# Start-up and attention rescheduling in the hand-synchronised macaron kernel: weight splits moved to GpSimd, first gate products issued early, per-block attention ends

A Trainium2 kernel in raw Bass, reviewed for correctness before it was run.

## The reference

~~~python
import numpy as np
import jax
import jax.numpy as jnp
def _softmax(x, axis=-1):
    return jax.nn.softmax(x, axis=axis)
def _gelu(x):
    return jax.nn.gelu(x, approximate=True)
def _silu(x):
    return jax.nn.silu(x)
def _sigmoid(x):
    return jax.nn.sigmoid(x)
def _layernorm(x, axis=-1, eps=1e-05):
    m = jnp.mean(x, axis=axis, keepdims=True)
    v = jnp.var(x, axis=axis, keepdims=True)
    return (x - m) / jnp.sqrt(v + eps)
def _scatter_add(tgt, idx, src, axis=0):
    return tgt.at[idx].add(src)
def _segment_sum(src, seg, n):
    return jax.ops.segment_sum(src, seg, n)
kernel_name = 'mk_macaron_d1_jaxref_r8_c6a4de'
def setup_inputs(seed: int=0):
    np.random.seed(seed)
    _w = jnp.asarray
    def _L0_attn_setup():
        import jax, jax.numpy as jnp
        import numpy as np
        EPS = 1e-05
        NUM_HEADS = 16
        def _linear_attention(x, Wq, Wk, Wv, Wo, bo):
            B, L, E = x.shape
            H = NUM_HEADS
            D = E // H
            q = (x @ Wq.T).reshape(B, L, H, D)
            k = (x @ Wk.T).reshape(B, L, H, D)
            v = (x @ Wv.T).reshape(B, L, H, D)
            phi_q = jax.nn.elu(q) + 1.0
            phi_k = jax.nn.elu(k) + 1.0
            pq = jnp.moveaxis(phi_q, 1, 0)
            pk = jnp.moveaxis(phi_k, 1, 0)
            vt = jnp.moveaxis(v, 1, 0)
            S0 = jnp.zeros((B, H, D, D), x.dtype)
            z0 = jnp.zeros((B, H, D), x.dtype)
            def step(carry, inp):
                S, z = carry
                pq_t, pk_t, v_t = inp
                S = S + pk_t[..., :, None] * v_t[..., None, :]
                z = z + pk_t
                num = jnp.einsum('bhd,bhde->bhe', pq_t, S)
                den = jnp.sum(pq_t * z, axis=-1, keepdims=True) + EPS
                return ((S, z), num / den)
            (_, _), out = jax.lax.scan(step, (S0, z0), (pq, pk, vt))
            out = jnp.moveaxis(out, 0, 1).reshape(B, L, E)
            return out @ Wo.T + bo
        key = jax.random.key(seed)
        ks = jax.random.split(key, 6)
        B, L, E = (4, 512, 128)
        s = 1.0 / np.sqrt(E)
        return {'x': jax.random.normal(ks[0], (B, L, E), jnp.float32), 'Wq': jax.random.normal(ks[1], (E, E), jnp.float32) * s, 'Wk': jax.random.normal(ks[2], (E, E), jnp.float32) * s, 'Wv': jax.random.normal(ks[3], (E, E), jnp.float32) * s, 'Wo': jax.random.normal(ks[4], (E, E), jnp.float32) * s, 'bo': jnp.zeros((E,), jnp.float32)}
    _L0_attn_in = _L0_attn_setup()
    def _L0_ffn_setup():
        import jax, jax.numpy as jnp
        import numpy as np
        NUM_EXPERTS = 8
        HIDDEN = 128
        FFN = 512
        BATCH = 2
        SEQ = 256
        key = jax.random.key(seed)
        k_x, k_g, k_u, k_d = jax.random.split(key, 4)
        scale_in = 1.0 / np.sqrt(HIDDEN)
        scale_mid = 1.0 / np.sqrt(FFN)
        return {'hidden_states': jax.random.normal(k_x, (BATCH, SEQ, HIDDEN), dtype=jnp.float32), 'Wg': jax.random.normal(k_g, (NUM_EXPERTS, HIDDEN, FFN), dtype=jnp.float32) * scale_in, 'Wu': jax.random.normal(k_u, (NUM_EXPERTS, HIDDEN, FFN), dtype=jnp.float32) * scale_in, 'Wd': jax.random.normal(k_d, (NUM_EXPERTS, FFN, HIDDEN), dtype=jnp.float32) * scale_mid}
    _L0_ffn_in = _L0_ffn_setup()
    _d = {'L0_attn_x': _L0_attn_in['x'], 'L0_attn_Wq': _L0_attn_in['Wq'], 'L0_attn_Wk': _L0_attn_in['Wk'], 'L0_attn_Wv': _L0_attn_in['Wv'], 'L0_attn_Wo': _L0_attn_in['Wo'], 'L0_attn_bo': _L0_attn_in['bo'], 'L0_ffn_Wg': _L0_ffn_in['Wg'], 'L0_ffn_Wu': _L0_ffn_in['Wu'], 'L0_ffn_Wd': _L0_ffn_in['Wd']}
    _x0 = _d['L0_attn_x']
    _d['L0_attn_x'] = jax.random.normal(jax.random.fold_in(jax.random.key(seed), 1), (8, 1024, 128), dtype=_x0.dtype)
    del _x0
    return _d
def reference(L0_attn_x, L0_attn_Wq, L0_attn_Wk, L0_attn_Wv, L0_attn_Wo, L0_attn_bo, L0_ffn_Wg, L0_ffn_Wu, L0_ffn_Wd):
    def _L0_attn_ref(x, Wq, Wk, Wv, Wo, bo):
        import jax, jax.numpy as jnp
        import numpy as np
        EPS = 1e-05
        NUM_HEADS = 16
        def _linear_attention(x, Wq, Wk, Wv, Wo, bo):
            B, L, E = x.shape
            H = NUM_HEADS
            D = E // H
            q = (x @ Wq.T).reshape(B, L, H, D)
            k = (x @ Wk.T).reshape(B, L, H, D)
            v = (x @ Wv.T).reshape(B, L, H, D)
            phi_q = jax.nn.elu(q) + 1.0
            phi_k = jax.nn.elu(k) + 1.0
            pq = jnp.moveaxis(phi_q, 1, 0)
            pk = jnp.moveaxis(phi_k, 1, 0)
            vt = jnp.moveaxis(v, 1, 0)
            S0 = jnp.zeros((B, H, D, D), x.dtype)
            z0 = jnp.zeros((B, H, D), x.dtype)
            def step(carry, inp):
                S, z = carry
                pq_t, pk_t, v_t = inp
                S = S + pk_t[..., :, None] * v_t[..., None, :]
                z = z + pk_t
                num = jnp.einsum('bhd,bhde->bhe', pq_t, S)
                den = jnp.sum(pq_t * z, axis=-1, keepdims=True) + EPS
                return ((S, z), num / den)
            (_, _), out = jax.lax.scan(step, (S0, z0), (pq, pk, vt))
            out = jnp.moveaxis(out, 0, 1).reshape(B, L, E)
            return out @ Wo.T + bo
        return _linear_attention(x, Wq, Wk, Wv, Wo, bo)
    def _L0_ffn_ref(hidden_states, Wg, Wu, Wd):
        import jax, jax.numpy as jnp
        import numpy as np
        NUM_EXPERTS = 8
        HIDDEN = 128
        FFN = 512
        BATCH = 2
        SEQ = 256
        B, S, H = hidden_states.shape
        x = hidden_states.reshape(-1, H)
        def expert_step(acc, w):
            wg, wu, wd = w
            h = jax.nn.silu(x @ wg) * (x @ wu)
            return (acc + h @ wd, None)
        acc, _ = jax.lax.scan(expert_step, jnp.zeros_like(x), (Wg, Wu, Wd))
        return acc.reshape(B, S, H)
    x = L0_attn_x
    x = x + 0.5 * _L0_ffn_ref(_layernorm(x, axis=-1), L0_ffn_Wg, L0_ffn_Wu, L0_ffn_Wd)
    x = x + _L0_attn_ref(_layernorm(x, axis=-1), L0_attn_Wq, L0_attn_Wk, L0_attn_Wv, L0_attn_Wo, L0_attn_bo)
    x = x + 0.5 * _L0_ffn_ref(_layernorm(x, axis=-1), L0_ffn_Wg, L0_ffn_Wu, L0_ffn_Wd)
    return x
_drawn_inputs = setup_inputs
def setup_inputs(seed=0):
    import zlib
    import numpy as np
    out = dict(_drawn_inputs(seed))
    spreads = {'L0_attn_bo': (0.0, 0.1)}
    factors = {'L0_attn_Wq': 4.188}
    for name, (base, spread) in spreads.items():
        noise = np.random.default_rng([zlib.crc32(name.encode()), seed]).standard_normal(out[name].shape)
        drawn = base * np.exp(spread * noise) if base else spread * noise
        out[name] = jnp.asarray(drawn.astype(out[name].dtype))
    for name, factor in factors.items():
        out[name] = (out[name] * factor).astype(out[name].dtype)
    return out
~~~

## The kernel before

This version passed the check below.

~~~python
from contextlib import ExitStack
import concourse.bass as bass
from concourse import mybir
P = 128
F32 = mybir.dt.float32
F16 = mybir.dt.float16
I32 = mybir.dt.int32
ALU = mybir.AluOpType
ACT = mybir.ActivationFunctionType
AX = mybir.AxisListType
LN_EPS = 1e-5
ATT_EPS = 1e-5
HEADS = 16
W_EXP = 4
H_EXP = 2 * (7 + W_EXP + 1) - 15
LAG = 6
class Step:
    def __init__(self, engine, slot, signal, emit, after, inc=1):
        self.engine, self.slot, self.sem_name, self.emit = engine, slot, signal, emit
        self.use, self.value = None, None
        self.after, self.inc = [s for s in after if s is not None], inc
class Use:
    def __init__(self, start, end, index):
        self.start, self.end, self.index = start, end, index
        self.readers, self.before = [], None
    def free(self):
        return self.before.readers if self.before else []
class Ring:
    def __init__(self, n):
        self.uses = [[] for _ in range(n)]
    def take(self, start, length, fixed=False):
        while True:
            for index, uses in enumerate(self.uses):
                if all(u.end < start or u.start > start + length - 1 for u in uses):
                    use = Use(start, start + length - 1, index)
                    uses.append(use)
                    return use
            assert not fixed, "no buffer is free"
            start += 1
    def free_from(self, start, length):
        while any(u.end >= start and u.start < start + length for uses in self.uses for u in uses):
            start += 1
        return start
    def link(self):
        for uses in self.uses:
            uses.sort(key=lambda u: u.start)
            for a, b in zip(uses, uses[1:]):
                b.before = a
def macaron_program(nc, x_d, wq_d, wk_d, wv_d, wo_d, bo_d, wg_d, wu_d, wd_d, out_d):
    B, L, E = x_d.shape
    X, _, FF = wg_d.shape
    D = E // HEADS
    T = 512
    TT = T // P
    BB = L // T
    NB = B * BB
    SL = FF // P
    NC = X * SL
    assert E == P and BB == 2 and FF % P == 0 and L % T == 0
    order = [(1, 0), (1, 1), (1, 2)]
    for b in range(3, B):
        order += [(2, b - 3), (1, b)]
    order += [(2, b) for b in range(B - 3, B)]
    segs = [(f, b * BB + j) for f, b in order for j in range(BB)]
    seg_of = {fb: s for s, fb in enumerate(segs)}
    NU = len(segs) * NC
    ctx = ExitStack()
    with ctx:
        def sb(name, shape, dt=F32):
            return ctx.enter_context(nc.sbuf_tensor(name, shape, dt))
        wg_hi, wg_lo = sb("wg_hi", [P, NC * P], F16), sb("wg_lo", [P, NC * P], F16)
        wu_hi, wu_lo = sb("wu_hi", [P, NC * P], F16), sb("wu_lo", [P, NC * P], F16)
        wd_hi, wd_lo = sb("wd_hi", [P, NC * P], F16), sb("wd_lo", [P, NC * P], F16)
        x_tok = sb("x_tok", [P, NB * TT, E])
        n_raw = NC * P
        NKV = 3
        names = [("k_act", L), ("k_lin", L), ("q_act", L), ("q_lin", L), ("v_T", L), ("rden", L), ("num", L),
                 ("k_rep", 3 * L), ("q_rep", 3 * L), ("kv", NKV * L)]
        arena = sb("arena", [P, max(3 * n_raw, sum(n for _, n in names))])
        raw = {w: arena[:, i * n_raw:(i + 1) * n_raw] for i, w in enumerate(("g", "u", "d"))}
        part, at = {}, 0
        for name, n in names:
            part[name] = arena[:, at:at + n]
            at += n
        silu_sb = sb("silu_sb", [P, 3, T])
        NH = 2
        h_sb = sb("h_sb", [P, NH, 2, T])
        NHS = 4
        h_hi, h_lo = sb("h_hi", [P, NHS, 2, T], F16), sb("h_lo", [P, NHS, 2, T], F16)
        NX, NL = 3, 3
        xn_hi, xn_lo = sb("xn_hi", [P, NX, T], F16), sb("xn_lo", [P, NX, T], F16)
        down_sb = sb("down_sb", [P, 2, T])
        xn_tok = sb("xn_tok", [P, NL, T])
        xa_hi, xa_lo = sb("xa_hi", [P, BB, T], F16), sb("xa_lo", [P, BB, T], F16)
        stats = sb("stats", [P, NL, TT, 6])
        mean_var = sb("mean_var", [P, NL, TT, 2])
        var_eps = sb("var_eps", [P, NL, TT])
        rstd = sb("rstd", [P, NL, TT])
        minus_mean, shift = sb("minus_mean", [P, NL, TT]), sb("shift", [P, NL, TT])
        minus_half = sb("minus_half", [P, TT])
        ident = sb("ident", [P, P])
        head_ones = sb("head_ones", [P, P])
        ones, max_diag = sb("ones", [P, P]), sb("max_diag", [P, P])
        w_att = {w: sb(f"w{w}_raw", [P, P]) for w in "qkvo"}
        w_att_T = {w: sb(f"w{w}_T", [P, P]) for w in "qkvo"}
        att_hi = {w: sb(f"w{w}_hi", [P, P], F16) for w in "qkv"}
        att_lo = {w: sb(f"w{w}_lo", [P, P], F16) for w in "qkv"}
        bo_all = sb("bo_all", [P, P])
        warm = sb("warm", [P, TT])
        scal = sb("scal", [P, 48])
        def col(i):
            return scal[:, i:i + 1]
        amax_part = sb("amax_part", [P, 3, 4])
        scaled = "gudqkv"
        at_w = {w: 6 * i for i, w in enumerate(scaled)}
        amax_row = {w: col(at_w[w]) for w in scaled}
        amax_all = {w: col(at_w[w] + 1) for w in scaled}
        pow2_raw = {w: col(at_w[w] + 2) for w in scaled}
        w_scale = {w: col(at_w[w] + 4) for w in scaled}
        w_unscale = {w: col(at_w[w] + 5) for w in scaled}
        h_scale, gu_unscale, out_scale = col(36), col(37), col(38)
        psum = [ctx.enter_context(nc.psum_tensor(f"bank{i}", [P, T], F32)) for i in range(8)]
        gate_ps, up_ps, down_ps, misc_ps = psum[0:2], psum[2:4], psum[4:6], psum[6:8]
        scratch = nc.dram_tensor("rep_scratch", (B, 2, P, L), F32, kind="Internal").ap()
        steps = []
        def step(engine, slot, signal, emit, after=(), inc=1):
            s = Step(engine, slot, signal, emit, after, inc)
            steps.append(s)
            return s
        misc = Ring(2)
        xn_ring, ln_ring = Ring(NX), Ring(NL)
        rep_ring = {"k": Ring(3), "q": Ring(3)}
        def dma(slot, signal, out, in_, after=()):
            return step("sync", slot, signal, lambda e: e.dma_start(out, in_), after, 16)
        V, S, G, TE = nc.vector, nc.scalar, nc.gpsimd, nc.tensor
        def on_dve(slot, signal, emit, after=()):
            return step("vector", slot, signal, lambda e: emit(), after)
        def on_act(slot, signal, emit, after=()):
            return step("scalar", slot, signal, lambda e: emit(), after)
        def on_pool(slot, signal, emit, after=()):
            return step("gpsimd", slot, signal, lambda e: emit(), after)
        def on_pe(slot, signal, emit, after=()):
            return step("tensor", slot, signal, lambda e: emit(), after)
        def on_pe_misc(slot, hold, signal, emit, after=()):
            use = misc.take(slot, hold)
            bank = misc_ps[use.index]
            s = step("tensor", use.start, signal, lambda e: emit(bank), after)
            s.use = use
            return s, use, bank
        x_rows = x_d.rearrange("b l e -> (b l) e")
        out_rows = out_d.rearrange("b l e -> (b l) e")
        def block_rows(rows, blk):
            return rows[blk * T:(blk + 1) * T, :].rearrange("(t p) e -> p t e", p=P)
        load_x = {}
        def load_block(blk, slot):
            load_x[blk] = dma(slot, f"x_in{blk}", x_tok[:, blk * TT:(blk + 1) * TT, :], block_rows(x_rows, blk))
        load_block(0, -70)
        NP = 4
        load_w = {}
        for w, src in (("g", wg_d), ("u", wu_d)):
            for i in range(NP):
                dst = raw[w][:, i * n_raw // NP:(i + 1) * n_raw // NP].rearrange("p (x f) -> p x f", f=FF)
                load_w[w, i] = dma(-59, f"w{w}_in{i}", dst,
                                   src[i * X // NP:(i + 1) * X // NP, :, :].rearrange("x e f -> e x f"))
        for i in range(NP):
            dst = raw["d"][:, i * n_raw // NP:(i + 1) * n_raw // NP].rearrange("p (c e) -> p c e", e=E)
            load_w["d", i] = dma(-58, f"wd_in{i}", dst,
                                 wd_d[i * X // NP:(i + 1) * X // NP, :, :].rearrange("x (j p) e -> p (x j) e", p=P))
        load_block(1, -57)
        load_att = {w: dma(-56, f"w{w}_in", w_att[w][:, :], src)
                    for w, src in zip("qkvo", (wq_d, wk_d, wv_d, wo_d))}
        load_bo = dma(-56, "bo_in", bo_all[:, :], bo_d.rearrange("(a e) -> a e", a=1).to_broadcast([P, E]))
        for blk in range(2, NB):
            load_block(blk, -55)
        zero_id = on_pool(-70, "pool_const", lambda: G.memset(ident[:, :], 0.0))
        one_head = on_pool(-70, "pool_const", lambda: G.memset(head_ones[:, :], 1.0))
        ones_ok = on_pool(-70, "pool_const", lambda: G.memset(ones[:, :], 1.0))
        half_c = on_pool(-70, "pool_const", lambda: G.memset(minus_half[:, :], -0.5))
        ident_ok = on_pool(-70, "pool_const", lambda: G.affine_select(
            out=ident[:, :], in_=ident[:, :], compare_op=ALU.not_equal, fill=1.0,
            base=0, pattern=[[-1, P]], channel_multiplier=1), [zero_id])
        by_head = head_ones[:, :].rearrange("p (h d) -> p h d", d=D)
        low_ok = on_pool(-70, "pool_const", lambda: G.affine_select(
            out=by_head, in_=by_head, compare_op=ALU.is_ge, fill=0.0,
            base=0, pattern=[[-D, HEADS], [0, D]], channel_multiplier=1), [one_head])
        heads_ok = on_pool(-70, "pool_const", lambda: G.affine_select(
            out=by_head, in_=by_head, compare_op=ALU.is_ge, fill=0.0,
            base=D - 1, pattern=[[D, HEADS], [0, D]], channel_multiplier=-1), [low_ok])
        on_act(-60, "warm", lambda: S.activation(warm[:, :], minus_half[:, :], ACT.Silu), [half_c])
        exp_mask = 0x7F800000
        scale_ok, last_spread = {}, []
        def weight_max(w, slots):
            n = "gud".index(w)
            parts = [on_dve(slot, "w_max", lambda i=i: V.tensor_reduce(
                amax_part[:, n, i:i + 1], raw[w][:, i * n_raw // NP:(i + 1) * n_raw // NP], AX.X, ALU.max,
                apply_absolute_value=True), [load_w[w, i]]) for i, slot in enumerate(slots)]
            return on_dve(slots[-1], "w_max", lambda: V.tensor_reduce(
                amax_row[w], amax_part[:, n, :], AX.X, ALU.max), parts)
        def weight_scale(w, slot, row, pe_after=0):
            diag = on_dve(slot, "w_max", lambda: V.tensor_scalar(
                max_diag[:, :], ident[:, :], amax_row[w], None, ALU.mult), [row, ident_ok] + last_spread)
            spread, use, bank = on_pe_misc(slot + pe_after, 2, "misc", lambda bank: TE.matmul(
                bank[:, 0:P], ones[:, :], max_diag[:, :], start=True, stop=True), [diag, ones_ok])
            last_spread[:] = [spread]
            slot = use.start + 1
            every = on_dve(slot, "w_scale", lambda: V.tensor_reduce(
                amax_all[w], bank[:, 0:P], AX.X, ALU.max), [spread])
            use.readers = [every]
            power = on_dve(slot, "w_scale", lambda: V.tensor_scalar(
                pow2_raw[w].bitcast(I32), amax_all[w].bitcast(I32), exp_mask, None, ALU.bitwise_and), [every])
            unscale = on_dve(slot, "w_scale", lambda: V.tensor_scalar(
                w_unscale[w], pow2_raw[w], 2.0 ** -60, 2.0 ** -W_EXP, ALU.max, ALU.mult), [power])
            scale_ok[w] = on_dve(slot, "w_scale", lambda: V.reciprocal(w_scale[w], w_unscale[w]), [unscale])
        w_hi = {"g": wg_hi, "u": wu_hi, "d": wd_hi}
        w_lo = {"g": wg_lo, "u": wu_lo, "d": wd_lo}
        split_ok = {}
        def weight_split(w, x, slot):
            cut = slice(x * FF, (x + 1) * FF)
            hi = on_act(slot, "w_hi", lambda: S.activation(
                w_hi[w][:, cut], raw[w][:, cut], ACT.Copy, scale=w_scale[w]), [scale_ok[w]])
            split_ok[w, x] = on_dve(slot + 1, "w_lo", lambda: V.scalar_tensor_tensor(
                w_lo[w][:, cut], raw[w][:, cut], w_scale[w], w_hi[w][:, cut], ALU.mult, ALU.subtract), [hi])
        weight_scale("g", -54, weight_max("g", [-57] * NP))
        weight_scale("u", -48, weight_max("u", [-50] * NP))
        hscale_ok = on_dve(-46, "w_scale", lambda: V.tensor_scalar(
            h_scale, w_scale["g"], 2.0 ** -H_EXP, None, ALU.mult), [scale_ok["g"]])
        gu_ok = on_dve(-46, "w_scale", lambda: V.tensor_scalar(
            gu_unscale, w_unscale["g"], w_unscale["u"], 0.5 * 2.0 ** H_EXP, ALU.mult, ALU.mult), [scale_ok["u"]])
        weight_split("g", 0, -46)
        weight_split("u", 0, -45)
        d_diag, d_spread, d_split = -1, 1, 2
        weight_scale("d", d_diag, weight_max("d", [-49, -42, -41, -40]), d_spread - d_diag)
        out_scale_ok = on_dve(d_split, "w_scale", lambda: V.tensor_tensor(
            out_scale, gu_unscale, w_unscale["d"], ALU.mult), [gu_ok, scale_ok["d"]])
        weight_split("d", 0, d_split)
        for x in range(1, X):
            for i, w in enumerate("gud"):
                weight_split(w, x, SL * (x - 1) + (4 if w == "d" else -1) + i)
        att_w_ok = {}
        att_w_pace, spread_after = 18, 5
        for i, w in enumerate("qkvo"):
            t, use, bank = on_pe_misc(12 + att_w_pace * i, 2, "misc", lambda bank, w=w: TE.transpose(
                bank[:, 0:P], w_att[w][:, :], ident[:, :]), [load_att[w], ident_ok])
            copied = on_act(use.start + 1, "w_att_T", lambda bank=bank, w=w: S.activation(
                w_att_T[w][:, :], bank[:, 0:P], ACT.Copy), [t])
            use.readers = [copied]
            att_w_ok[w] = copied
            if w == "o":
                continue
            at = use.start + 3
            row = on_dve(at, "w_max", lambda w=w: V.tensor_reduce(
                amax_row[w], w_att_T[w][:, :], AX.X, ALU.max, apply_absolute_value=True), [copied])
            weight_scale(w, at + 1, row, spread_after)
            hi = on_act(at + spread_after + 4, "w_hi", lambda w=w: S.activation(
                att_hi[w][:, :], w_att_T[w][:, :], ACT.Copy, scale=w_scale[w]), [scale_ok[w]])
            att_w_ok[w] = on_dve(at + spread_after + 6, "w_lo", lambda w=w: V.scalar_tensor_tensor(
                att_lo[w][:, :], w_att_T[w][:, :], w_scale[w], att_hi[w][:, :], ALU.mult, ALU.subtract), [hi])
        x_ok = {blk: [load_x[blk]] for blk in range(NB)}
        x_read = {blk: [] for blk in range(NB)}
        def layer_norm(blk, slot, gap):
            use = ln_ring.take(slot, 14)
            i, slot = use.index, use.start
            tiles = [x_tok[:, blk * TT + t, :] for t in range(TT)]
            def do_stats():
                for t in range(TT):
                    last = V.bn_stats(stats[:, i, t, :], tiles[t])
                return last
            def do_aggr():
                for t in range(TT):
                    last = V.bn_aggr(mean_var[:, i, t, :], stats[:, i, t, :])
                return last
            st = on_dve(slot, "ln_stats", do_stats, x_ok[blk] + use_free(use))
            ag = on_dve(slot + 1, "ln_mean_var", do_aggr, [st])
            ve = on_pool(slot + 1, "ln_var_eps", lambda: G.tensor_scalar(
                var_eps[:, i, :], mean_var[:, i, :, 1], LN_EPS, None, ALU.add), [ag])
            rs = on_pool(slot + 1, "ln_rstd", lambda: G.tensor_tensor(
                rstd[:, i, :], var_eps[:, i, :], minus_half[:, :], ALU.pow), [ve, half_c])
            mm = on_pool(slot + 1, "ln_minus_mean", lambda: G.tensor_scalar(
                minus_mean[:, i, :], mean_var[:, i, :, 0], -1.0, None, ALU.mult), [ag])
            sh = on_pool(slot + 1, "ln_shift", lambda: G.tensor_tensor(
                shift[:, i, :], minus_mean[:, i, :], rstd[:, i, :], ALU.mult), [rs, mm])
            def do_norm(first):
                for t in (first, first + 1):
                    last = S.activation(xn_tok[:, i, t * P:(t + 1) * P], tiles[t], ACT.Identity,
                                        bias=shift[:, i, t:t + 1], scale=rstd[:, i, t:t + 1])
                return last
            for first in range(0, TT, 2):
                nm = on_act(slot + 3 + first // 2, "ln_norm", lambda first=first: do_norm(first), [sh])
            def do_T(bank):
                for t in range(TT):
                    last = TE.transpose(bank[:, t * P:(t + 1) * P], xn_tok[:, i, t * P:(t + 1) * P], ident[:, :])
                return last
            tr, muse, bank = on_pe_misc(slot + 7, 1 + gap, "misc", do_T, [nm, ident_ok])
            assert muse.start <= use.end, "the layer norm's buffers are held too shortly"
            use.end = muse.start
            use.readers = [tr]
            x_read[blk] = [nm, st]
            return tr, muse, bank
        def use_free(use):
            return [("free", use)]
        xn_use, xn_ready = {}, {}
        g_done, u_done, silu_done, h_done, hi_done, lo_done, d_done = {}, {}, {}, {}, {}, {}, {}
        evac_done = {}
        def prepare(s, slot):
            tr, muse, bank = layer_norm(segs[s][1], slot, gap=2)
            use = xn_ring.take(muse.start, NC * (s + 1) - muse.start, fixed=True)
            xn_use[s], i = use, use.index
            hi = on_act(muse.start + 1, "xn_hi", lambda: S.activation(
                xn_hi[:, i, :], bank[:, :], ACT.Copy), [tr] + use_free(use))
            lo = on_dve(muse.start + 2, "xn_lo", lambda: V.tensor_tensor(
                xn_lo[:, i, :], bank[:, :], xn_hi[:, i, :], ALU.subtract), [hi])
            muse.readers = [lo]
            xn_ready[s] = [lo]
        def ffn_products(n):
            s, c = divmod(n, NC)
            i = xn_use[s].index
            cut = slice(c * P, (c + 1) * P)
            hi, lo = xn_hi[:, i, :], xn_lo[:, i, :]
            def three(bank, w_hi, w_lo):
                TE.matmul(bank[:, :], w_hi[:, cut], hi, start=True, stop=False)
                TE.matmul(bank[:, :], w_hi[:, cut], lo, start=False, stop=False)
                return TE.matmul(bank[:, :], w_lo[:, cut], hi, start=False, stop=True)
            first = s == 0 and c % SL == 0
            g_done[n] = on_pe(n, "gate", lambda: three(gate_ps[n % 2], wg_hi, wg_lo),
                              (xn_ready[s] if c == 0 else []) + ([split_ok["g", c // SL]] if first else [])
                              + [silu_done.get(n - 2)])
            u_done[n] = on_pe(n, "up", lambda: three(up_ps[n % 2], wu_hi, wu_lo),
                              ([split_ok["u", c // SL]] if first else []) + [h_done.get(n - 2)])
            if c == NC - 1:
                xn_use[s].readers = [u_done[n]]
        def ffn_down(n):
            s, c = divmod(n, NC)
            cut, bank = slice(c * P, (c + 1) * P), down_ps[s % 2]
            i, half = n // 2 % NHS, n % 2
            def three():
                TE.matmul(bank[:, :], wd_lo[:, cut], h_hi[:, i, half, :], start=c == 0, stop=False)
                TE.matmul(bank[:, :], wd_hi[:, cut], h_hi[:, i, half, :], start=False, stop=False)
                return TE.matmul(bank[:, :], wd_hi[:, cut], h_lo[:, i, half, :], start=False, stop=c == NC - 1)
            d_done[n] = on_pe(n + LAG, "down", three,
                              [lo_done[n // 2], evac_done.get(s - 2) if c == 0 else None]
                              + ([split_ok["d", c // SL]] if s == 0 and c % SL == 0 else []))
        def ffn_silu(n):
            silu_done[n] = on_act(n, "silu", lambda: S.activation(
                silu_sb[:, n % 3, :], gate_ps[n % 2][:, :], ACT.Silu, scale=w_unscale["g"]),
                [g_done[n], h_done.get(n - 3)] + ([scale_ok["g"]] if n == 0 else []))
        def ffn_h(n):
            h_done[n] = on_dve(n, "h", lambda: V.scalar_tensor_tensor(
                h_sb[:, n // 2 % NH, n % 2, :], silu_sb[:, n % 3, :], h_scale, up_ps[n % 2][:, :],
                ALU.mult, ALU.mult),
                [silu_done[n], u_done[n], lo_done.get(n // 2 - NH)] + ([hscale_ok] if n == 0 else []))
        def ffn_split(pair):
            i, read = pair % NHS, d_done.get(2 * (pair - NHS) + 1)
            hi_done[pair] = on_act(2 * pair + 2, "h_hi", lambda: S.activation(
                h_hi[:, i, :, :], h_sb[:, pair % NH, :, :], ACT.Copy), [h_done[2 * pair + 1], read])
            lo_done[pair] = on_dve(2 * pair + 2, "h_lo", lambda: V.tensor_tensor(
                h_lo[:, i, :, :], h_sb[:, pair % NH, :, :], h_hi[:, i, :, :], ALU.subtract),
                [hi_done[pair], read])
        resid_T = {}
        def finish_segment(s):
            f, blk = segs[s]
            end = NC * (s + 1) - 1 + LAG
            evac_done[s] = on_act(end + 1, "down_evac", lambda: S.activation(
                down_sb[:, s % 2, :], down_ps[s % 2][:, :], ACT.Copy, scale=out_scale),
                [d_done[NC * (s + 1) - 1], resid_T.get(s - 2)] + ([out_scale_ok] if s == 0 else []))
            def do_T(bank):
                for t in range(TT):
                    last = TE.transpose(bank[:, t * P:(t + 1) * P], down_sb[:, s % 2, t * P:(t + 1) * P], ident[:, :])
                return last
            tr, muse, bank = on_pe_misc(end + 3, 3, "misc", do_T, [evac_done[s], ident_ok])
            resid_T[s] = tr
            xb = x_tok[:, blk * TT:(blk + 1) * TT, :].rearrange("p t e -> p (t e)")
            add = on_dve(muse.start + 1, "resid", lambda: V.tensor_tensor(xb, bank[:, :], xb, ALU.add),
                         [tr] + x_ok[blk] + x_read[blk])
            muse.readers = [add]
            x_ok[blk] = [add]
            if f == 2:
                dma(muse.start + 2, "out", block_rows(out_rows, blk), x_tok[:, blk * TT:(blk + 1) * TT, :], [add])
            return muse.start + 2
        last = {}
        def project(bank, w, j):
            TE.matmul(bank[:, :], att_hi[w][:, :], xa_hi[:, j, :], start=True, stop=False)
            TE.matmul(bank[:, :], att_hi[w][:, :], xa_lo[:, j, :], start=False, stop=False)
            return TE.matmul(bank[:, :], att_lo[w][:, :], xa_hi[:, j, :], start=False, stop=True)
        def attention(b, slot):
            ka, kl, qa, ql = part["k_act"], part["k_lin"], part["q_act"], part["q_lin"]
            vT, rden, num = part["v_T"], part["rden"], part["num"]
            act_of = {"k": (ka, kl), "q": (qa, ql)}
            raw_ok = {"k": [], "q": []}
            v_ok, xn_ok = [], []
            for j in range(BB):
                blk = b * BB + j
                half = slice(j * T, (j + 1) * T)
                tr, muse, bank = layer_norm(blk, slot, gap=2)
                hi = on_act(muse.start + 1, "xa_hi", lambda bank=bank, j=j: S.activation(
                    xa_hi[:, j, :], bank[:, :], ACT.Copy), [tr] + last.get(("xa", j), []))
                xn = on_dve(muse.start + 2, "xa_lo", lambda bank=bank, j=j: V.tensor_tensor(
                    xa_lo[:, j, :], bank[:, :], xa_hi[:, j, :], ALU.subtract), [hi])
                muse.readers = [xn]
                xb = x_tok[:, blk * TT:(blk + 1) * TT, :]
                bias = bo_all[:, :].rearrange("p (a e) -> p a e", a=1).to_broadcast([P, TT, E])
                x_ok[blk] = [on_pool(muse.start + 1, "x_bias", lambda xb=xb, bias=bias: G.tensor_tensor(
                    xb, xb, bias, ALU.add), x_ok[blk] + x_read[blk] + [load_bo])]
                x_read[blk] = []
                xn_ok.append(xn)
                at = muse.start + 5
                for w in "kq":
                    pr, use, bank = on_pe_misc(at, 2, "misc", lambda bank, w=w, j=j: project(
                        bank, w, j), [xn, att_w_ok[w]])
                    at = use.start + 1
                    act, lin = act_of[w]
                    on_act(use.start + 1, f"{w}_evac", lambda w=w, bank=bank, act=act, half=half: S.activation(
                        act[:, half], bank[:, :], ACT.Copy, scale=w_unscale[w]), [pr] + last.get(w + "_act", []))
                    ev = on_act(use.start + 1, f"{w}_evac", lambda w=w, bank=bank, lin=lin, half=half: S.activation(
                        lin[:, half], bank[:, :], ACT.Relu, scale=w_unscale[w]), [pr] + last.get(w + "_lin", []))
                    raw_ok[w].append(ev)
                    use.readers = [ev]
                slot += 6
            at += 3
            v_at = misc.free_from(at + 1, BB + 1)
            at = v_at - 1
            for j in range(BB):
                half = slice(j * T, (j + 1) * T)
                pr, use, bank = on_pe_misc(v_at, 2 + j, "misc", lambda bank, j=j: project(
                    bank, "v", j), [xn_ok[j], att_w_ok["v"]])
                ev = on_act(use.end, "v_evac", lambda bank=bank, half=half: S.activation(
                    vT[:, half], bank[:, :], ACT.Copy, scale=w_unscale["v"]), [pr] + last.get("v_T", []))
                use.readers = [ev]
                v_ok.append(ev)
                last["xa", j] = [pr]
            phi_ok = {}
            for w in "kq":
                act, lin = act_of[w]
                ex = on_act(at, "exp", lambda act=act: S.activation(act[:, :], act[:, :], ACT.Exp), raw_ok[w])
                phi_ok[w] = [on_dve(at + 1 + j + (2 if w == "q" else 0), "phi",
                                    lambda act=act, lin=lin, j=j: V.scalar_tensor_tensor(
                    act[:, j * T:(j + 1) * T], act[:, j * T:(j + 1) * T], 1.0, lin[:, j * T:(j + 1) * T],
                    ALU.min, ALU.add), [ex]) for j in range(BB)]
            store = {w: dma(at + 3 + 2 * i, f"store_{w}", scratch[b, i, :, :], act_of[w][0][:, :], phi_ok[w])
                     for i, w in enumerate("kq")}
            at += 7 + at % 2
            rep = {}
            pace = 8
            for d in range(D):
                for i, w in enumerate("kq"):
                    start = at - 2 + d * pace - pace if d else at - 2
                    use = rep_ring[w].take(start, at + (d + 1) * pace + 4 - start, fixed=True)
                    buf = part[w + "_rep"][:, use.index * L:(use.index + 1) * L]
                    src = scratch[b, i, :, :].rearrange("(h d) t -> h d t", d=D)[:, d:d + 1, :]
                    ld = dma(use.start, f"{w}_rep{use.index}", buf, src.to_broadcast([HEADS, D, L]),
                             [store[w]] + use_free(use))
                    rep[w, d] = use, buf, ld
            z = None
            pz = []
            for j in range(BB):
                half = slice(j * T, (j + 1) * T)
                z0 = z
                z = on_dve(at - 1 + j, "z_scan", lambda half=half, j=j: V.tensor_tensor_scan(
                    kl[:, half], ka[:, half], ka[:, half], 0.0 if j == 0 else kl[:, j * T - 1:j * T],
                    ALU.add, ALU.bypass), phi_ok["k"] + [z0])
                pz.append(on_pool(at + j, "q_z", lambda half=half: G.tensor_tensor(
                    ql[:, half], qa[:, half], kl[:, half], ALU.mult), [z] + phi_ok["q"]))
            rden_ok = [None, None]
            recips = []
            for j in range(BB):
                half = slice(j * T, (j + 1) * T)
                dn, use, bank = on_pe_misc(at + 5 + j, 2, "misc", lambda bank, half=half: TE.matmul(
                    bank[:, :], head_ones[:, :], ql[:, half], start=True, stop=True), [pz[j], heads_ok])
                dn_sb = on_act(use.start + 1, "den_evac", lambda bank=bank, half=half: S.activation(
                    rden[:, half], bank[:, :], ACT.Copy, bias=ATT_EPS), [dn] + last.get("rden", []))
                use.readers = [dn_sb]
                for i in range(TT):
                    cut = slice(j * T + i * P, j * T + (i + 1) * P)
                    recips.append(on_dve(at + spread_after + 4 + pace * (j * TT + i), "recip", lambda cut=cut: V.reciprocal(
                        rden[:, cut], rden[:, cut]), [dn_sb]))
                rden_ok[j] = recips[-1]
            last["k_lin"], last["q_lin"] = pz, [dn]
            last["k_act"], last["q_act"] = [store["k"], z], [store["q"]] + pz
            num_ok = [None] * BB
            for d in range(D):
                ku, kbuf, kld = rep["k", d]
                qu, qbuf, qld = rep["q", d]
                t0, buf = at + pace * d, part["kv"][:, d % NKV * L:(d % NKV + 1) * L]
                for j in range(BB):
                    half = slice(j * T, (j + 1) * T)
                    k1 = on_pool(t0 + j, "k_v", lambda buf=buf, kbuf=kbuf, half=half: G.tensor_tensor(
                        buf[:, half], kbuf[:, half], vT[:, half], ALU.mult),
                        [kld, v_ok[j]] + last.get(("kv", d % NKV), []))
                ku.readers = [k1]
                sc = on_dve(t0 + 3, "kv_scan", lambda buf=buf: V.tensor_tensor_scan(
                    buf, buf, buf, 0.0, ALU.add, ALU.bypass), [k1])
                dst = num if d == 0 else buf
                m = on_dve(t0 + 5, "q_state", lambda dst=dst, qbuf=qbuf, buf=buf: V.tensor_tensor(
                    dst, qbuf, buf, ALU.mult), [sc, qld] + (last.get("num", []) if d == 0 else []))
                qu.readers = [m]
                last["kv", d % NKV] = [m]
                for j in range(BB):
                    half = slice(j * T, (j + 1) * T)
                    if d == 0:
                        num_ok[j] = m
                        continue
                    num_ok[j] = on_pool(t0 + 6 + j, "num_add", lambda half=half, buf=buf: G.tensor_tensor(
                        num[:, half], num[:, half], buf[:, half], ALU.add), [m, num_ok[j]])
                    last["kv", d % NKV] = [num_ok[j]]
            last["v_T"] = [k1]
            wo_read = []
            for j in range(BB):
                blk = b * BB + j
                half = slice(j * T, (j + 1) * T)
                t0 = at + pace * D + 1 + 2 * j
                dv = on_dve(t0, "att_out", lambda half=half: V.tensor_tensor(
                    num[:, half], num[:, half], rden[:, half], ALU.mult), [num_ok[j], rden_ok[j]])
                def do_wo(bank, j=j):
                    for t in range(TT):
                        mm = TE.matmul(bank[:, t * P:(t + 1) * P], num[:, j * T + t * P:j * T + (t + 1) * P],
                                       w_att_T["o"][:, :], start=True, stop=True)
                    return mm
                wo, use, bank = on_pe_misc(t0 + 3, 2, "misc", do_wo, [dv, att_w_ok["o"]])
                xb = x_tok[:, blk * TT:(blk + 1) * TT, :].rearrange("p t e -> p (t e)")
                add = on_dve(use.start + 1, "resid", lambda xb=xb, bank=bank: V.tensor_tensor(
                    xb, bank[:, :], xb, ALU.add), [wo] + x_ok[blk])
                use.readers = [add]
                x_ok[blk], x_read[blk] = [add], []
                wo_read.append(wo)
                last["rden"] = [dv]
            last["num"] = wo_read
            return use.start + 2
        att_len = 110
        first_after = {b: NC * (seg_of[1, b * BB + BB - 1] + 1) + LAG + 5 for b in range(B)}
        att_at = {B - 1: first_after[B - 1]}
        for b in range(B - 2, -1, -1):
            att_at[b] = att_at[b + 1] - att_len
            assert att_at[b] >= first_after[b] or b == 0
        att_at[0] = first_after[0]
        events = []
        for s in range(len(segs)):
            events.append((NC * s - 16 if s else -66, 1, "prepare", s))
            events.append((NC * (s + 1) + LAG, 0, "finish", s))
        events += [(att_at[b], 2, "attention", b) for b in range(B)]
        events += [(n, 3, "unit", n) for n in range(NU)]
        att_end = {}
        for slot, _, what, i in sorted(events):
            if what == "unit":
                ffn_products(i)
                ffn_silu(i)
                ffn_h(i)
                if i % 2:
                    ffn_split(i // 2)
                    ffn_down(i - 1)
                    ffn_down(i)
            elif what == "finish":
                finish_segment(i)
            elif what == "attention":
                att_end[i] = attention(i, slot)
            else:
                if segs[i][0] == 2:
                    slot = max(slot, att_end[segs[i][1] // BB] if segs[i][1] % BB == BB - 1 else slot)
                prepare(i, slot)
        for ring in (misc, xn_ring, ln_ring, *rep_ring.values()):
            ring.link()
        core_signals = {"gate": 0, "up": 1, "down": 2, "silu": 0, "h_hi": 1, "h": 0, "h_lo": 1}
        engines = {e: [] for e in ("sync", "tensor", "scalar", "vector", "gpsimd")}
        for s in steps:
            s.after = [r for a in s.after for r in (a[1].free() if isinstance(a, tuple) else [a])]
            if s.use is not None:
                s.after += s.use.free()
            engines[s.engine].append(s)
        awaited = {id(a) for s in steps for a in s.after}
        signals = {}
        for queue in engines.values():
            queue.sort(key=lambda s: (s.slot, core_signals.get(s.sem_name, 5)))
            for s in queue:
                if id(s) in awaited or s.sem_name == "out":
                    entry = signals.setdefault(s.sem_name, [s.engine, 0])
                    assert entry[0] == s.engine, "a semaphore is signalled by one engine"
                    entry[1] += s.inc
                    s.value = entry[1]
        sems = {name: ctx.enter_context(nc.semaphore(name)) for name in signals}
        def run(engine, eng):
            seen = {}
            for s in engines[engine]:
                for a in s.after:
                    if seen.get(a.sem_name, 0) < a.value:
                        eng.wait_ge(sems[a.sem_name], a.value)
                        seen[a.sem_name] = a.value
                made = s.emit(eng)
                if s.value is not None:
                    made.then_inc(sems[s.sem_name], s.inc)
        block = ctx.enter_context(nc.Block())
        @block.sync
        def _(eng):
            run("sync", eng)
            eng.wait_ge(sems["out"], signals["out"][1])
        @block.tensor
        def _(eng):
            run("tensor", eng)
        @block.scalar
        def _(eng):
            run("scalar", eng)
        @block.vector
        def _(eng):
            run("vector", eng)
        @block.gpsimd
        def _(eng):
            run("gpsimd", eng)
_INS = ['L0_attn_x', 'L0_attn_Wq', 'L0_attn_Wk', 'L0_attn_Wv', 'L0_attn_Wo', 'L0_attn_bo',
        'L0_ffn_Wg', 'L0_ffn_Wu', 'L0_ffn_Wd']
def kernel(**inputs):
    import numpy as _np
    import concourse.bacc as _bacc
    from concourse import mybir as _mybir
    from concourse.bass_utils import run_bass_kernel_spmd as _run
    nc = _bacc.Bacc("TRN2", target_bir_lowering=False, num_devices=1)
    arrays, args = {}, []
    for name in _INS:
        a = _np.ascontiguousarray(inputs[name])
        arrays[f"in_{name}"] = a
        args.append(nc.dram_tensor(f"in_{name}", a.shape, _mybir.dt.from_np(a.dtype), kind="ExternalInput").ap())
    shape = inputs['L0_attn_x'].shape
    out = nc.dram_tensor("out_0", shape, _mybir.dt.float32, kind="ExternalOutput").ap()
    macaron_program(nc, *args, out)
    r = _run(nc, [arrays], core_ids=[0])
    return r.results[0]["out_0"]
~~~

## The change

The change shortens the start of the kernel and evens out the engine queues. Most low-half weight splits move from VectorE to GpSimd, the first expert's gate weights are split as soon as their scale is known, and the first two gate products are issued before the up-weight scale is computed. In the attention phase the reciprocals start two slots earlier, the output projection one slot later, and one down product is pulled forward beside each exp. Each second-FFN layer norm now waits for the end of its own block's attention.

~~~diff
--- before.py
+++ after.py
@@ -185,9 +185,10 @@
             base=0, pattern=[[-D, HEADS], [0, D]], channel_multiplier=1), [one_head])
         heads_ok = on_pool(-70, "pool_const", lambda: G.affine_select(
             out=by_head, in_=by_head, compare_op=ALU.is_ge, fill=0.0,
             base=D - 1, pattern=[[D, HEADS], [0, D]], channel_multiplier=-1), [low_ok])
-        on_act(-60, "warm", lambda: S.activation(warm[:, :], minus_half[:, :], ACT.Silu), [half_c])
+        on_act(-70, "warm", lambda: S.activation(warm[:, :], minus_half[:, :], ACT.Silu), [half_c])
+        early_gates = -51
         exp_mask = 0x7F800000
         scale_ok, last_spread = {}, []
         def weight_max(w, slots):
             n = "gud".index(w)
@@ -213,27 +214,28 @@
             scale_ok[w] = on_dve(slot, "w_scale", lambda: V.reciprocal(w_scale[w], w_unscale[w]), [unscale])
         w_hi = {"g": wg_hi, "u": wu_hi, "d": wd_hi}
         w_lo = {"g": wg_lo, "u": wu_lo, "d": wd_lo}
         split_ok = {}
-        def weight_split(w, x, slot):
+        def weight_split(w, x, slot, on_lo=on_pool):
             cut = slice(x * FF, (x + 1) * FF)
             hi = on_act(slot, "w_hi", lambda: S.activation(
                 w_hi[w][:, cut], raw[w][:, cut], ACT.Copy, scale=w_scale[w]), [scale_ok[w]])
-            split_ok[w, x] = on_dve(slot + 1, "w_lo", lambda: V.scalar_tensor_tensor(
+            eng, name = (G, "w_lo_pool") if on_lo is on_pool else (V, "w_lo")
+            split_ok[w, x] = on_lo(slot + 1, name, lambda: eng.scalar_tensor_tensor(
                 w_lo[w][:, cut], raw[w][:, cut], w_scale[w], w_hi[w][:, cut], ALU.mult, ALU.subtract), [hi])
         weight_scale("g", -54, weight_max("g", [-57] * NP))
-        weight_scale("u", -48, weight_max("u", [-50] * NP))
+        weight_split("g", 0, early_gates - 1)
+        weight_scale("u", -48, weight_max("u", [-54, -52, -50, -50]))
         hscale_ok = on_dve(-46, "w_scale", lambda: V.tensor_scalar(
             h_scale, w_scale["g"], 2.0 ** -H_EXP, None, ALU.mult), [scale_ok["g"]])
         gu_ok = on_dve(-46, "w_scale", lambda: V.tensor_scalar(
             gu_unscale, w_unscale["g"], w_unscale["u"], 0.5 * 2.0 ** H_EXP, ALU.mult, ALU.mult), [scale_ok["u"]])
-        weight_split("g", 0, -46)
-        weight_split("u", 0, -45)
+        weight_split("u", 0, -45, on_dve)
         d_diag, d_spread, d_split = -1, 1, 2
-        weight_scale("d", d_diag, weight_max("d", [-49, -42, -41, -40]), d_spread - d_diag)
+        weight_scale("d", d_diag, weight_max("d", [-48, -42, -41, -40]), d_spread - d_diag)
         out_scale_ok = on_dve(d_split, "w_scale", lambda: V.tensor_tensor(
             out_scale, gu_unscale, w_unscale["d"], ALU.mult), [gu_ok, scale_ok["d"]])
-        weight_split("d", 0, d_split)
+        weight_split("d", 0, d_split, on_dve)
         for x in range(1, X):
             for i, w in enumerate("gud"):
                 weight_split(w, x, SL * (x - 1) + (4 if w == "d" else -1) + i)
         att_w_ok = {}
@@ -375,8 +377,10 @@
             x_ok[blk] = [add]
             if f == 2:
                 dma(muse.start + 2, "out", block_rows(out_rows, blk), x_tok[:, blk * TT:(blk + 1) * TT, :], [add])
             return muse.start + 2
+        exp_slots = []
+        att_end = {}
         last = {}
         def project(bank, w, j):
             TE.matmul(bank[:, :], att_hi[w][:, :], xa_hi[:, j, :], start=True, stop=False)
             TE.matmul(bank[:, :], att_hi[w][:, :], xa_lo[:, j, :], start=False, stop=False)
@@ -427,8 +431,9 @@
                 use.readers = [ev]
                 v_ok.append(ev)
                 last["xa", j] = [pr]
             phi_ok = {}
+            exp_slots.append(at)
             for w in "kq":
                 act, lin = act_of[w]
                 ex = on_act(at, "exp", lambda act=act: S.activation(act[:, :], act[:, :], ACT.Exp), raw_ok[w])
                 phi_ok[w] = [on_dve(at + 1 + j + (2 if w == "q" else 0), "phi",
@@ -469,9 +474,9 @@
                     rden[:, half], bank[:, :], ACT.Copy, bias=ATT_EPS), [dn] + last.get("rden", []))
                 use.readers = [dn_sb]
                 for i in range(TT):
                     cut = slice(j * T + i * P, j * T + (i + 1) * P)
-                    recips.append(on_dve(at + spread_after + 4 + pace * (j * TT + i), "recip", lambda cut=cut: V.reciprocal(
+                    recips.append(on_dve(at + 7 + pace * (j * TT + i), "recip", lambda cut=cut: V.reciprocal(
                         rden[:, cut], rden[:, cut]), [dn_sb]))
                 rden_ok[j] = recips[-1]
             last["k_lin"], last["q_lin"] = pz, [dn]
             last["k_act"], last["q_act"] = [store["k"], z], [store["q"]] + pz
@@ -513,18 +518,18 @@
                     for t in range(TT):
                         mm = TE.matmul(bank[:, t * P:(t + 1) * P], num[:, j * T + t * P:j * T + (t + 1) * P],
                                        w_att_T["o"][:, :], start=True, stop=True)
                     return mm
-                wo, use, bank = on_pe_misc(t0 + 3, 2, "misc", do_wo, [dv, att_w_ok["o"]])
+                wo, use, bank = on_pe_misc(t0 + 4, 2, "misc", do_wo, [dv, att_w_ok["o"]])
                 xb = x_tok[:, blk * TT:(blk + 1) * TT, :].rearrange("p t e -> p (t e)")
                 add = on_dve(use.start + 1, "resid", lambda xb=xb, bank=bank: V.tensor_tensor(
                     xb, bank[:, :], xb, ALU.add), [wo] + x_ok[blk])
                 use.readers = [add]
                 x_ok[blk], x_read[blk] = [add], []
                 wo_read.append(wo)
+                att_end[blk] = use.start + 2
                 last["rden"] = [dv]
             last["num"] = wo_read
-            return use.start + 2
         att_len = 110
         first_after = {b: NC * (seg_of[1, b * BB + BB - 1] + 1) + LAG + 5 for b in range(B)}
         att_at = {B - 1: first_after[B - 1]}
         for b in range(B - 2, -1, -1):
@@ -536,9 +541,8 @@
             events.append((NC * s - 16 if s else -66, 1, "prepare", s))
             events.append((NC * (s + 1) + LAG, 0, "finish", s))
         events += [(att_at[b], 2, "attention", b) for b in range(B)]
         events += [(n, 3, "unit", n) for n in range(NU)]
-        att_end = {}
         for slot, _, what, i in sorted(events):
             if what == "unit":
                 ffn_products(i)
                 ffn_silu(i)
@@ -549,13 +553,17 @@
                     ffn_down(i)
             elif what == "finish":
                 finish_segment(i)
             elif what == "attention":
-                att_end[i] = attention(i, slot)
+                attention(i, slot)
             else:
                 if segs[i][0] == 2:
-                    slot = max(slot, att_end[segs[i][1] // BB] if segs[i][1] % BB == BB - 1 else slot)
+                    slot = max(slot, att_end[segs[i][1]])
                 prepare(i, slot)
+        for n in range(2):
+            g_done[n].slot = early_gates
+        for slot in exp_slots:
+            d_done[slot + 4 - LAG].slot = slot + 3
         for ring in (misc, xn_ring, ln_ring, *rep_ring.values()):
             ring.link()
         core_signals = {"gate": 0, "up": 1, "down": 2, "silu": 0, "h_hi": 1, "h": 0, "h_lo": 1}
         engines = {e: [] for e in ("sync", "tensor", "scalar", "vector", "gpsimd")}
~~~

## The check

The check is the build for the chip, then a run in the instruction-level simulator with its race detector on. The run must end, and the outputs must be finite and agree with the reference within bounds. The ways it can end:

A. it passes
B. a data race: two accesses to the same memory (SBUF, PSUM or DRAM) that nothing orders, a PSUM bank conflict among them
C. a semaphore race: a wait that different increments can meet, or an increment or clear that is not ordered with a wait and can change what the wait sees
D. deadlock or hang: instructions wait on each other for ever, whether the build finds the cycle, the simulator stops, or the run times out
E. NaN or inf turns up in an output or on the way
F. wrong values: finite, but they differ from the reference by more than the check allows
G. a read of memory that was never written or still holds another tile's data, or an access out of bounds
H. the build refuses the kernel: no space, an operand or instruction that the hardware rules do not allow, or a check of the builder such as low-precision accumulation
I. the chip stops the program with an error

## The review, before the run

Queues are sorted by `(slot, core_signals)`, and every entry in `after` becomes a wait on a monotone counter. The risks are a dependency pointing to a later slot, a lost transitive ordering, and an unsupported instruction.

**Weight splits on GpSimd.** The new signal `w_lo_pool` is raised only by gpsimd. `w_lo` stays on vector for u0, d0 and q/k/v, so the one-engine assert holds. The Pool step waits on `hi` (ACT), which waited on `scale_ok[w]`. That follows all four `weight_max` parts and therefore all four loads. Raw data, scale column and `w_hi` are all ordered before the read.

**Arena reuse.** `raw` overlaps `k_act`, `k_rep` and other attention buffers, and DVE order no longer covers the Pool reads. In segment 0 PE waits on every `split_ok["g"/"u"/"d", x]`; the last wait is for the down product n=28 at slot 34. The first arena overwrite is `k_evac` on ACT at slot 88, after projection `pr` on that same PE queue. DVE, DMA and Pool writes follow from that chain. Safe.

**Early gates.** PE order is transpose −59, g spread −54, gates 0 and 1 at −51, u spread −48. Gate 0 needs `xn_lo` (DVE −57) and the g0 low half (Pool −51). That half comes from ACT −52, from scale g (DVE −53), from the g spread (PE −54). Nothing there needs the u spread. Gate 1 reads columns of the same x=0 split and follows gate 0 on PE. Banks 0 and 1 have no other user then, and `gate` values keep order 1, 2.

**Max reductions.** The u parts at −54, −52, −50, −50 precede the row at −50. On DVE the g diagonal is emitted before u part 0, so the g diagonal is not blocked by it. The d parts still precede their row at −40.

**Attention ends.** Attentions start at 75, 183, 293, 403, 513, 623, 733, 843.
- For b=0, exp is at 99, the state loop starts at 107, t0 is 172 and 174, wo 176 and 178, resid 177 and 179, and `att_end` 178 and 180.
- Prepare for segment 6 moves from 176 to 178. Its transpose is at 185 and `xn_lo` at 187, before gate slot 192.
- b=7 has the same phase: wo 944, prepare 946, `xn_lo` 955, gate 960.
- The other batches finish before their prepares, and every `att_end` key exists by then. Without the max, stats at 176 would precede resid at 177 on DVE; the new line prevents that.
- Misc bank takes near the shifted wo still find a free bank, for example the finish at 392–394 beside wo 394–395. The fixed xn ring is not over-full.

**Reciprocals.** The denominator matmul sits at `at+5` and `at+6` with no earlier take there. `den_evac` is at `at+6` and the first reciprocal at `at+7`. The second half starts at `at+39` and ends at `at+63`, before `att_out` at `at+67`. It waits on `dn_sb` explicitly.

**Moved down product.** n = exp−2 goes from exp+4 to exp+3, sharing the slot with n−1, which was emitted first. Accumulation order and `down` values hold. `lo_done` is at slot exp or earlier. The indices run from 97 to 865, below NU = 1024.

**Numerics.** Scales are powers of two, so product and remainder are the same arithmetic on Pool. GpSimd touches only SBUF.

Least trust: `eng.scalar_tensor_tensor` on `nc.gpsimd`, with a pointer scalar, a mixed fp32/fp16 input pair and fp16 output. The earlier version used only `tensor_tensor`, `tensor_scalar`, `memset` and `affine_select` there. Nothing in the code proves the build accepts it, though no stated engine rule forbids it.

A 79%, B 4%, C 1%, D 4%, E 1%, F 1%, G 1%, H 8%, I 1%.

Forecast: A

## The result

The version was refused by the build.

~~~text
ValueError: I-23856: Engine Pool is invalid for TensorScalarPtr instruction. Must be DVE. A scalar_tensor_tensor runs only on the Vector engine (DVE), and the compiler refuses the program. Use nc.vector.scalar_tensor_tensor
  line 612, in _: run("gpsimd", eng)
  line 593, in run: made = s.emit(eng)
  line 141, in <lambda>: return step("gpsimd", slot, signal, lambda e: emit(), after)
  line 223, in <lambda>: split_ok[w, x] = on_lo(slot + 1, name, lambda: eng.scalar_tensor_tensor(
~~~

## The repair

A later version passed the same check. Against the failing version:

~~~diff
--- before.py
+++ after.py
@@ -215,12 +215,11 @@
         w_hi = {"g": wg_hi, "u": wu_hi, "d": wd_hi}
         w_lo = {"g": wg_lo, "u": wu_lo, "d": wd_lo}
         split_ok = {}
-        def weight_split(w, x, slot, on_lo=on_pool):
+        def weight_split(w, x, slot):
             cut = slice(x * FF, (x + 1) * FF)
             hi = on_act(slot, "w_hi", lambda: S.activation(
                 w_hi[w][:, cut], raw[w][:, cut], ACT.Copy, scale=w_scale[w]), [scale_ok[w]])
-            eng, name = (G, "w_lo_pool") if on_lo is on_pool else (V, "w_lo")
-            split_ok[w, x] = on_lo(slot + 1, name, lambda: eng.scalar_tensor_tensor(
+            split_ok[w, x] = on_dve(slot + 1, "w_lo", lambda: V.scalar_tensor_tensor(
                 w_lo[w][:, cut], raw[w][:, cut], w_scale[w], w_hi[w][:, cut], ALU.mult, ALU.subtract), [hi])
         weight_scale("g", -54, weight_max("g", [-57] * NP))
         weight_split("g", 0, early_gates - 1)
@@ -229,15 +228,15 @@
             h_scale, w_scale["g"], 2.0 ** -H_EXP, None, ALU.mult), [scale_ok["g"]])
         gu_ok = on_dve(-46, "w_scale", lambda: V.tensor_scalar(
             gu_unscale, w_unscale["g"], w_unscale["u"], 0.5 * 2.0 ** H_EXP, ALU.mult, ALU.mult), [scale_ok["u"]])
-        weight_split("u", 0, -45, on_dve)
-        d_diag, d_spread, d_split = -1, 1, 2
+        weight_split("u", 0, -45)
+        d_diag, d_spread, d_split = -1, 0, 2
         weight_scale("d", d_diag, weight_max("d", [-48, -42, -41, -40]), d_spread - d_diag)
         out_scale_ok = on_dve(d_split, "w_scale", lambda: V.tensor_tensor(
             out_scale, gu_unscale, w_unscale["d"], ALU.mult), [gu_ok, scale_ok["d"]])
-        weight_split("d", 0, d_split, on_dve)
+        weight_split("d", 0, d_split)
         for x in range(1, X):
-            for i, w in enumerate("gud"):
-                weight_split(w, x, SL * (x - 1) + (4 if w == "d" else -1) + i)
+            for after, w in ((-1, "g"), (0, "u"), (6, "d")):
+                weight_split(w, x, SL * (x - 1) + after)
         att_w_ok = {}
         att_w_pace, spread_after = 18, 5
         for i, w in enumerate("qkvo"):
~~~

## Which parts matter

Each of these was run through the same check:

- only the part of the repair at lines 222 to 223 (from `eng, name = (G, "w_lo_pool") if on_lo is on_pool else (V, "w_lo")`) of the failing version: passed the check
- only the part of the repair at lines 232 to 233 (from `weight_split("u", 0, -45, on_dve)`) of the failing version: was refused by the build, as before
- only the part of the repair at lines 237 to 240 (from `weight_split("d", 0, d_split, on_dve)`) of the failing version: was refused by the build, as before

## Why

**The fault.** The change gives `weight_split` a default engine, `def weight_split(w, x, slot, on_lo=on_pool):`. It then picks the engine object with `eng, name = (G, "w_lo_pool") if on_lo is on_pool else (V, "w_lo")` and calls `eng.scalar_tensor_tensor(` on it. With the default, `eng` is `G`, which is `nc.gpsimd`. The build accepts that instruction only on VectorE: "Engine Pool is invalid for TensorScalarPtr instruction. Must be DVE."

**How many calls are affected.** `X` is 8. The call `weight_split("g", 0, early_gates - 1)` takes the default, and so do the three calls for each x from 1 to 7 in the loop. That makes 1 + 21 = 22 splits bound for GpSimd. Only u and d of x = 0 pass `on_dve`.

**When it is raised.** The steps hold lambdas, so nothing is checked when `weight_split` is called. The scheduling code runs to its end first: ring takes, `link()`, sorting, and the assert that one engine signals a semaphore. The call to `nc.gpsimd` happens only in `made = s.emit(eng)` inside `run("gpsimd", eng)`, and the trace shows exactly that path.

By slot, the first such step in the GpSimd queue is the g split of x = 0, at −52 + 1 = −51. The loop's earliest is at slot 0. The trace does not print w or x, so this follows from the sort in the code. The build stops there, and neither the simulator nor its race detector sees the program.

**What removes it.** The part at lines 222 to 223 replaces the engine choice with `split_ok[w, x] = on_dve(slot + 1, "w_lo", lambda: V.scalar_tensor_tensor(`. Run alone, it passed. It is a cure: the same operands and operation now sit on an engine that has the instruction, with the same wait on `hi`, and the signal is `w_lo` again, raised by vector only.

**What does not.** Two other parts were run alone and were refused as before.
- Lines 232 to 233 drop `on_dve` from the u call and change `d_spread` from 1 to 0.
- Lines 237 to 240 drop `on_dve` from the d call and write the loop over `x` differently, with the same slots.

By themselves, dropping those arguments would send the u or the d split of x = 0 to GpSimd as well, so neither could help. Once lines 222 to 223 are repaired, the argument is unused and its removal is tidying. The new `d_spread` is pacing; the passing run of lines 222 to 223 alone kept the old pacing. Removing `on_lo` from the signature was not run alone.

That same run kept the early gates, the earlier warm-up, the moved reciprocals, the later output projection, the per-block `att_end` and the moved down product. None of them fails this check with the splits on VectorE.

**Not settled.** The orderings that existed only with the splits on GpSimd were never exercised. Splitting the work there into a `tensor_scalar` and a `tensor_tensor` might be accepted, but this is not run. The earlier GpSimd `tensor_scalar` calls used immediates, not a per-partition scalar as `w_scale[w]` is.

## On a chip

The program never reaches a chip by this path, because the tool message says that the compiler refuses it. What GpSimd would do with such an instruction is not shown by anything here.

## The review in hindsight

The review named the right instruction under "Least trust": `eng.scalar_tensor_tensor` on `nc.gpsimd`, with the remark that the earlier version used only four other operations there. It then chose A and gave H 8%.

The step that went wrong is "Nothing in the code proves the build accepts it, though no stated engine rule forbids it." Silence about the instruction was counted as near-permission. The section "Weight splits on GpSimd" had likewise checked only semaphores and waits, taking the instruction as available. "Numerics" assumed "the same arithmetic on Pool".

The code offered evidence against it. In the version that passed, every `scalar_tensor_tensor` is on `V`: the weight splits, `att_lo`, `ffn_h` and `phi`. Every `G` call is a `memset`, `affine_select`, `tensor_scalar` or `tensor_tensor`. The Trainium skill's page "VectorE: DVE Perf Modes" also names `scalar_tensor_tensor` among VectorE instructions, and its GPSIMD page never lists it. That is not proof, but 22 new calls with no precedent deserved far more than 8%.

The review's ordering checks on the gates, attention ends, reciprocals and down product agree with the run of lines 222 to 223 alone, which kept those changes and passed.

## What to carry to other kernels

When a change moves an instruction to another engine, check first that the target engine has that instruction, before any work on semaphores or slots. Look for the same call on the same engine in a version that passed; if there is none, treat the build's acceptance as the main open question. `scalar_tensor_tensor` runs only on VectorE, although `tensor_scalar` with immediates and `tensor_tensor` were accepted on GpSimd in this kernel. When steps are stored as lambdas, a bad engine call surfaces only at emission, which in this kernel comes after all the scheduling asserts have passed.
